# Attention row maxima turned by a Vector 32×32 block transpose instead of a PE transpose and a Scalar copy

A Trainium2 kernel in raw Bass, reviewed for correctness before it was run.

## The reference

~~~python
import numpy as np
import jax
import jax.numpy as jnp
def _softmax(x, axis=-1):
    return jax.nn.softmax(x, axis=axis)
def _gelu(x):
    return jax.nn.gelu(x, approximate=True)
def _silu(x):
    return jax.nn.silu(x)
def _sigmoid(x):
    return jax.nn.sigmoid(x)
def _layernorm(x, axis=-1, eps=1e-05):
    m = jnp.mean(x, axis=axis, keepdims=True)
    v = jnp.var(x, axis=axis, keepdims=True)
    return (x - m) / jnp.sqrt(v + eps)
def _scatter_add(tgt, idx, src, axis=0):
    return tgt.at[idx].add(src)
def _segment_sum(src, seg, n):
    return jax.ops.segment_sum(src, seg, n)
kernel_name = 'mk_seq_preln_d1_jaxref_r8_dae108'
def setup_inputs(seed: int=0):
    np.random.seed(seed)
    _w = jnp.asarray
    def _L0_attn_setup():
        import jax, jax.numpy as jnp
        import numpy as np
        HIDDEN = 512
        HEADS = 32
        D_K = HIDDEN // HEADS
        key = jax.random.key(seed)
        ks = jax.random.split(key, 5)
        scale = 1.0 / np.sqrt(HIDDEN)
        x = jax.random.normal(ks[0], (2, 256, HIDDEN), dtype=jnp.float32)
        w_q = jax.random.uniform(ks[1], (HIDDEN, HIDDEN), jnp.float32, -scale, scale)
        w_k = jax.random.uniform(ks[2], (HIDDEN, HIDDEN), jnp.float32, -scale, scale)
        w_v = jax.random.uniform(ks[3], (HIDDEN, HIDDEN), jnp.float32, -scale, scale)
        w_o = jax.random.uniform(ks[4], (HIDDEN, HIDDEN), jnp.float32, -scale, scale)
        return {'x': x, 'w_q': w_q, 'w_k': w_k, 'w_v': w_v, 'w_o': w_o}
    _L0_attn_in = _L0_attn_setup()
    def _L0_ffn_setup():
        import jax, jax.numpy as jnp
        import numpy as np
        H, F, E, K = (512, 800, 8, 2)
        B, S = (1, 64)
        key = jax.random.key(seed)
        k0, k1, k2, k3, k4 = jax.random.split(key, 5)
        x = jax.random.normal(k0, (B, S, H), dtype=jnp.float32)
        gate_w = jax.random.normal(k1, (E, H), dtype=jnp.float32) * 0.02
        w1 = jax.random.normal(k2, (E, F, H), dtype=jnp.float32) * 0.02
        w3 = jax.random.normal(k3, (E, F, H), dtype=jnp.float32) * 0.02
        w2 = jax.random.normal(k4, (E, H, F), dtype=jnp.float32) * 0.02
        return {'x': x, 'gate_w': gate_w, 'w1': w1, 'w2': w2, 'w3': w3}
    _L0_ffn_in = _L0_ffn_setup()
    _d = {'L0_attn_x': _L0_attn_in['x'], 'L0_attn_w_q': _L0_attn_in['w_q'], 'L0_attn_w_k': _L0_attn_in['w_k'], 'L0_attn_w_v': _L0_attn_in['w_v'], 'L0_attn_w_o': _L0_attn_in['w_o'], 'L0_ffn_gate_w': _L0_ffn_in['gate_w'], 'L0_ffn_w1': _L0_ffn_in['w1'], 'L0_ffn_w2': _L0_ffn_in['w2'], 'L0_ffn_w3': _L0_ffn_in['w3']}
    _x0 = _d['L0_attn_x']
    _d['L0_attn_x'] = jax.random.normal(jax.random.fold_in(jax.random.key(seed), 1), (2, 512, 512), dtype=_x0.dtype)
    del _x0
    return _d
def reference(L0_attn_x, L0_attn_w_q, L0_attn_w_k, L0_attn_w_v, L0_attn_w_o, L0_ffn_gate_w, L0_ffn_w1, L0_ffn_w2, L0_ffn_w3):
    def _L0_attn_ref(x, w_q, w_k, w_v, w_o):
        import jax, jax.numpy as jnp
        import numpy as np
        HIDDEN = 512
        HEADS = 32
        D_K = HIDDEN // HEADS
        B, S, _ = x.shape
        def proj(w):
            y = jnp.einsum('bsd,ed->bse', x, w)
            return y.reshape(B, S, HEADS, D_K).transpose(0, 2, 1, 3)
        q, k, v = (proj(w_q), proj(w_k), proj(w_v))
        scores = jnp.einsum('bhqd,bhkd->bhqk', q, k) / jnp.sqrt(jnp.float32(D_K))
        attn = jax.nn.softmax(scores, axis=-1)
        out = jnp.einsum('bhqk,bhkd->bhqd', attn, v)
        out = out.transpose(0, 2, 1, 3).reshape(B, S, HIDDEN)
        return jnp.einsum('bse,oe->bso', out, w_o)
    def _L0_ffn_ref(x, gate_w, w1, w2, w3):
        import jax, jax.numpy as jnp
        import numpy as np
        H, F, E, K = (512, 800, 8, 2)
        B, S = (1, 64)
        b, s, h = x.shape
        xt = x.reshape(-1, h)
        T = xt.shape[0]
        logits = xt @ gate_w.T
        probs = jax.nn.softmax(logits, axis=-1)
        top_vals, top_idx = jax.lax.top_k(probs, K)
        top_vals = top_vals / jnp.sum(top_vals, axis=-1, keepdims=True)
        w_full = jnp.zeros((T, E), dtype=xt.dtype).at[jnp.arange(T)[:, None], top_idx].add(top_vals)
        h1 = jnp.einsum('th,efh->tef', xt, w1)
        h3 = jnp.einsum('th,efh->tef', xt, w3)
        act = jax.nn.silu(h1) * h3
        expert_out = jnp.einsum('tef,ehf->teh', act, w2)
        y = jnp.einsum('te,teh->th', w_full, expert_out)
        return y.reshape(b, s, h)
    x = L0_attn_x
    x = x + _L0_attn_ref(_layernorm(x, axis=-1), L0_attn_w_q, L0_attn_w_k, L0_attn_w_v, L0_attn_w_o)
    x = x + _L0_ffn_ref(_layernorm(x, axis=-1), L0_ffn_gate_w, L0_ffn_w1, L0_ffn_w2, L0_ffn_w3)
    return x
_drawn_inputs = setup_inputs
def setup_inputs(seed=0):
    import zlib
    import numpy as np
    out = dict(_drawn_inputs(seed))
    spreads = {}
    factors = {'L0_attn_w_q': 5.831,
     'L0_attn_w_k': 4.907,
     'L0_attn_w_v': 3.023,
     'L0_attn_w_o': 3.0,
     'L0_ffn_gate_w': 3.956,
     'L0_ffn_w1': 3.502,
     'L0_ffn_w2': 3.421,
     'L0_ffn_w3': 3.413}
    for name, (base, spread) in spreads.items():
        noise = np.random.default_rng([zlib.crc32(name.encode()), seed]).standard_normal(out[name].shape)
        drawn = base * np.exp(spread * noise) if base else spread * noise
        out[name] = jnp.asarray(drawn.astype(out[name].dtype))
    for name, factor in factors.items():
        out[name] = (out[name] * factor).astype(out[name].dtype)
    return out
~~~

## The kernel before

This version passed the check below.

Parts that the change does not touch are left out, as marked.

~~~python
import concourse.bass as bass
from concourse import mybir
from contextlib import ExitStack
P = 128
B, S, HID = 2, 512, 512
NH, D = 32, 16
T = B * S
NT = T // P
TPB = S // P
HC = HID // P
E, F, TOPK = 8, 800, 2
FC = -(-F // P)
FTAIL = F - (FC - 1) * P
STACK = 3 * FTAIL
GH = 4
NG = B * NH // GH
UNITS = 8
PROD = 3
ROWS = PROD * D
HALF = 64
RING = 4
SUBS = 3
CAP_0 = 2 * P
CAP = 302
STEP = 12
CAP_MORE = 2 * P
CAPS = [CAP_0] + [CAP - STEP * n for n in range(E - 1)]
EXTRA = 7
MT = E + EXTRA
THIRDS = sum(c > 2 * P for c in CAPS)
LAST = E - 1
AHEAD = 28
FILL = {57: (0, 0, 2), 58: (0, 2, 3), 59: (0, 3, 4), 60: (1, 0, 1), 61: (1, 1, 2), 62: (1, 2, 3), 63: (1, 3, 4)}
MORE_AT = SUBS * LAST + 2
NSUB = MORE_AT + 2 * EXTRA
UNIT = 2 * HC * P
TUNIT = 2 * HC * FTAIL
NU = FC
LOADS = ((0, 2), (2, 4), (4, NU))
W13 = (FC - 1) * UNIT + TUNIT
PARTS = 3
EPS = 1e-5
def moe_layer(nc: bass.Bass, x, wq, wk, wv, wo, gw, w13, w2, w2t, out):
# ... lines 44 to 46 left out
    ALU, ACT, AX = mybir.AluOpType, mybir.ActivationFunctionType, mybir.AxisListType
    xn2_dram = nc.dram_tensor("xn2_rows", [1 + T, HID], f32, kind="Internal").ap()
    ctx = ExitStack()
    with ctx:
        def sem(name):
            return ctx.enter_context(nc.semaphore(name))
        def sb(c, name, shape, dt=f32):
            return c.enter_context(nc.sbuf_tensor(name, shape, dt))
        ident = sb(ctx, "ident", [P, P])
        idle_b = sb(ctx, "idle_b", [P, 2 * P], bf16)
        ones_b = sb(ctx, "ones_b", [P, P], bf16)
        before_b = sb(ctx, "before_b", [P, P], bf16)
        stats = sb(ctx, "stats", [P, NT, 6])
        aggr = sb(ctx, "aggr", [P, NT, 2])
        rstd = sb(ctx, "rstd", [P, NT])
        neg_max = sb(ctx, "neg_max", [P, 2, 4 * GH])
        max_rows = sb(ctx, "max_rows", [4 * GH, 2, P], f32r)
        e_of = sb(ctx, "e_of", [P, NT, E])
        e_before = sb(ctx, "e_before", [P, E, E])
        tile_of = sb(ctx, "tile_of", [P, E, E])
        sub_of = sb(ctx, "sub_of", [P, NSUB])
        full_at = sb(ctx, "full_at", [P, E, SUBS])
        key_bias = sb(ctx, "key_bias", [P, E])
        cap_bias = sb(ctx, "cap_bias", [P, E])
        row_of = sb(ctx, "row_of", [P, P])
        tokens_0 = sb(ctx, "tokens_0", [P, NT])
# ... lines 73 to 89 left out
        v_ones = sb(att, "v_ones", [P, NT, NH, D, 2])
        sum_rec = sb(att, "sum_rec", [P, 2, 2 * GH * S // P])
        rec_row = sb(att, "rec_row", [P, S])
        pro = ExitStack()
# ... lines 94 to 101 left out
        k3 = sb(att, "k_stack3", k_shape, f32r)
        qs, ks = (q0, q1, q2, q3), (k0, k1, k2, k3)
        pro = ExitStack()
        x_sb = sb(pro, "x_sb", [P, NT, HID])
# ... lines 106 to 196 left out
        ps4 = ctx.enter_context(nc.psum_tensor("ps4", [P, 4, 512], f32))
        ps2 = ctx.enter_context(nc.psum_tensor("ps2", [P, 2, 512], f32))
        ps_o = ctx.enter_context(nc.psum_tensor("ps_o", [P, 512], f32))
        ps_m = ctx.enter_context(nc.psum_tensor("ps_m", [P, 512], f32))
        banks = [ps4[:, i, :] for i in range(4)] + [ps2[:, i, :] for i in range(2)] + [ps_o[:, :], ps_m[:, :]]
        NB = len(banks)
# ... lines 203 to 262 left out
        N_CONST = 18
# ... lines 264 to 276 left out
        for j in jobs:
            c += j[0] in "tqk"
            d_count.append(c)
        nj = len(jobs) // B
        bank_of = [n % NB for n in range(nj)] + [(0, 1, 2, 6, 3)[n % 5] for n in range(nj - 1)] + [6]
        job_bank = [banks[k] for k in bank_of]
        early = [divmod(n, 4 * TPB) for n in range(8 * TPB)]
        between = [[early.pop(0) for _ in range(count)]
                   for count in (0, 0, 0, 3, 3, 3, 3, 3, 3, 2, 3, 3, 2, 2, 2)]
        def job_read(eng, n):
            if jobs[n][0] in "tqk":
                eng.wait_ge(s_jd, d_count[n])
            eng.wait_ge(s_ja, a_count[n])
        def head_at(g, j, rows):
            at, slot, row = (g // 2) % RING, 2 * (g % 2) + j // 2, HALF * (j % 2)
            return [t[at][row:row + rows, slot, :] for t in (qs, ks)]
        def scores_at(u2):
            pair, par = divmod(u2, 2)
            slot, qt = divmod(pair, TPB)
            return 2 * slot + par, qt, par * 2 * TPB + slot * TPB + qt
        turns = []
        for s in range(-2, NG):
            lead = 2 if s < 0 else 7
            turns += [(s + 2, u2) for u2 in range(lead)]
            turns += [(s + 1, "maxima")] * (s + 1 >= 0)
            turns += [(s + 2, u2) for u2 in range(lead, 4 * TPB)]
        turns = [t for t in turns if t[0] < NG]
        steps, b = [], 0
        for a in range(TPB * (NG - 2)):
            steps.append((a, b))
            b += 1
            if a == AHEAD:
                steps.append((None, b))
                b += 1
        steps += [(None, n) for n in range(b, TPB * (NG + 1))]
        def group_done(a, b):
            if a is not None and a % TPB == 1:
                return a // TPB + 1
            return NG - 1 if b == TPB * (NG - 2) + 1 else None
        turns += [(t, "projection") for t in range(TPB)] + [(t, "router") for t in range(NT)]
        max_banks = [ps2[:, 0, :], ps2[:, 1, :], ps_m[:, :]]
        turn_of = {t: n for n, t in enumerate(turns)}
        def tiles_taken(eng):
            eng.wait_ge(s_slot, 1)
            return eng.value_load(more_i[0:1, 0:1], min_val=0, max_val=EXTRA) + E
        def cap_of(i):
            return CAPS[i] if isinstance(i, int) else CAP_MORE
        def subs_of(i):
# ... lines 325 to 335 left out
        def rows_tiles(i):
            return sum(by_rows(n) for n in range(i)) if isinstance(i, int) else i - THIRDS
        def downs_done(eng, i):
            if not isinstance(i, int) or i and by_rows(i - 1):
                eng.wait_ge(s_last, 2 * rows_tiles(i))
            elif i:
                eng.wait_ge(s_down, HC * thirds(i))
        def y_bank(i, m):
            return ps2[:, m, :] if by_rows(i) else (ps_o[:, :], ps2[:, 0, :], ps2[:, 1, :])[m]
# ... lines 345 to 348 left out
        def rows_bank(i, m):
            return (ps_m[:, :], ps2[:, 0, :], ps2[:, 1, :])[m] if isinstance(i, int) and i == 0 else (
                ps_m[:, :], ps_o[:, :])[m % 2]
        def max_bank(g, what):
            return max_banks[turn_of[g, what] % 3]
        def max_bank_free(eng, g, what):
            n = turn_of[g, what] - 3
            if n >= 0:
                before, what = turns[n]
                if what in ("maxima", "projection", "router"):
                    eng.wait_ge({"maxima": s_mr, "projection": s_res, "router": s_t2e}[what], before + 1)
                else:
                    eng.wait_ge(s_mx, before * 16 + what + 1)
        lg_banks = (ps_o[:, :], ps4[:, 2, :], ps4[:, 3, :])
        block = ctx.enter_context(nc.Block())
        @block.sync
        def _(sp):
            x_t = x.rearrange("(n p) h -> p n h", p=P)
            for half, done in ((0, s_x[0]), (1, s_x_more)):
                at = slice(half * TPB // 2, (half + 1) * TPB // 2)
                sp.dma_start(x_sb[:, at, :], x_t[:, at, :]).then_inc(done, 16)
            wq_c = wq.rearrange("p (c e) -> p c e", c=HC)
            sp.dma_start(w_raw[0][:, :, 0:P], wq_c[:, :, 0:P]).then_inc(s_wq0, 16)
            sp.dma_start(w_raw[0][:, :, P:HID], wq_c[:, :, P:HID]).then_inc(s_w[0], 16)
            for to, w, done in zip(w_raw[1:], (wk, wv), s_w[1:]):
                sp.dma_start(to, w.rearrange("p (c e) -> p c e", c=HC)).then_inc(done, 16)
            sp.dma_start(x_sb[:, TPB:NT, :], x_t[:, TPB:NT, :]).then_inc(s_x[1], 16)
            sp.wait_ge(s_zero, 3)
# ... lines 377 to 379 left out
            def ready(pair):
                if pair != 1:
                    sp.wait_ge(s_ones, min(pair + 1, RING))
                if pair >= RING:
                    sp.wait_ge(s_st, UNITS * (2 * (pair - RING) + 2))
                sp.wait_ge(s_jd, d_count[n_of["k", pair // HC, pair % HC]])
            def stack(pair, pars, kinds):
                at = pair % RING
                for par in pars:
                    for part, (qsrc, ksrc) in enumerate(((q_hi, k_hi), (q_lo, k_hi), (q_hi, k_lo))):
                        dst = slice(HALF * par + D * part, HALF * par + D * (part + 1))
                        for kind in kinds:
                            to, frm = (qs, qsrc) if kind == "q" else (ks, ksrc)
                            sp.dma_start(to[at][dst, :, :].bitcast(f32),
                                         frm[HALF * par:HALF * (par + 1), pair, :].bitcast(f32)).then_inc(s_stack[at], 16)
            for s in range(-4, NG + 2):
                g = s + 1
                if 0 <= g < NG:
                    sp.wait_ge(s_mr, g + 1)
                    for par in range(2):
                        row = HALF * par + ROWS
                        sp.dma_start(qs[(g // 2) % RING][row:row + 1, 2 * (g % 2):2 * (g % 2) + 2, :].bitcast(f32)
                                     .rearrange("a p (t c) -> a (p t) c", c=P),
                                     max_rows[8 * par:8 * par + 8, g % 2, :].bitcast(f32)).then_inc(s_row[g % 4], 16)
                g = s - 2
                if 0 <= g < NG and g % 2 == 1:
                    c = g // 2
                    sp.wait_ge(s_rc, c + 1)
                    if c >= 1:
                        sp.wait_ge(s_sh, c)
                    sp.dma_start(rec_row[0:P:D, :], sum_rec[:, c % 2, :]).then_inc(s_rb, 16)
                g = s - 1
                if 0 <= g < NG:
                    half, c = g % 2, g // 2
                    sp.wait_ge(s_or, g + 1)
                    if c >= 2:
                        sp.wait_ge(s_rb, 16 * (c - 1))
                    sp.dma_start(sum_rec[HALF * half:HALF * (half + 1), c % 2, :],
                                 o_raw[1:P:2 * D, half, :]).then_inc(s_so[half], 16)
                if s in (-4, -3) or s >= 0:
# ... lines 420 to 433 left out
                if 0 <= g < NG:
                    sp.dma_start(o_all[HALF * (g % 2):HALF * (g % 2 + 1), g // 2, :],
                                 o_raw[0:P:2, g % 2, :]).then_inc(s_oc[g % 2], 16)
                if s == 10:
# ... lines 438 to 491 left out
        def _(pool):
            pool.memset(idle_b[:, :], 1.0).then_inc(s_idle, 1)
            pool.memset(ident[:, :], 0.0).then_inc(s_zero, 1)
            pool.memset(before_b[:, :], 1.0).then_inc(s_zero, 1)
            pool.memset(rec_row[:, :], 0.0).then_inc(s_zero, 1)
# ... lines 497 to 541 left out
            for c in range(NG // 2 - 1):
                pool.wait_ge(s_sh, c + 1)
                for done in s_oc:
                    pool.wait_ge(done, 16 * (c + 1))
                pool.tensor_tensor(o_all[:, c, :], o_all[:, c, :], rec_all[:, :], ALU.mult).then_inc(s_on, 1)
                pool.wait_ge(s_on, c + 1)
# ... lines 548 to 573 left out
            def add_rows(i, count):
# ... lines 575 to 577 left out
                for m in range(n):
# ... lines 579 to 581 left out
                    pool.indirect_dma_start(
                        out=out[:, :], out_offset=bass.IndirectOffsetOnAxis(ap=to_now[0:rows, m:m + 1], axis=0),
                        in_=y_sb[0:rows, m, :], in_offset=None, compute_op=ALU.add).then_inc(s_add[m], 16)
            def added(i):
                for m in range(SUBS):
                    count = landed(i, m)
                    if not (isinstance(count, int) and count == 0):
                        pool.wait_ge(s_add[m], 16 * count)
            pool.wait_ge(s_where, 1)
# ... lines 591 to 613 left out
        def _(pe):
# ... lines 615 to 618 left out
            def pv(g, kc):
                if not 0 <= g < NG:
                    return
                pe.wait_ge(s_ex, UNITS * g + 2 * (kc + 1))
                if kc == 0 and g >= 1:
                    pe.wait_ge(s_or, g)
                for j in range(GH):
                    last = pe.matmul(ps_o[32 * j:32 * j + 32, :],
                                     v_ones[:, (g // 8) * TPB + kc, (g % 8) * GH + j, :, :].rearrange("p d o -> p (d o)"),
                                     probs_t[:, kc % 2, j, :], start=(kc == 0), stop=(kc == TPB - 1),
                                     tile_position=(0, 32 * j))
                last.then_inc(s_pv, 1)
            def max_t(g):
                pe.wait_ge(s_mx, 16 * (g + 1))
                max_bank_free(pe, g, "maxima")
                pe.transpose(max_bank(g, "maxima")[0:4 * GH, 0:P], neg_max[:, g % 2, :], ident[:, :]).then_inc(s_mt, 1)
            def key_max(g, u2):
                if g >= NG:
                    return
                j, qt, _ = scores_at(u2)
                q, k = head_at(g, j, ROWS)
                max_bank_free(pe, g, u2)
                pe.matmul(max_bank(g, u2), q[:, qt * P:(qt + 1) * P], k, start=True, stop=True).then_inc(s_sn, 1)
            def scores(g, u):
                if not 0 <= g < NG:
                    return
                n = g * UNITS + u
# ... lines 646 to 648 left out
                for c in range(2):
                    q, k = head_at(g, 2 * half + c, ROWS + 1)
                    last = pe.matmul(ps4[:, 2 * (n % 2) + c, :], k[:, kc * P:(kc + 1) * P], q, start=True, stop=True)
                last.then_inc(s_st, 1)
# ... lines 653 to 684 left out
            for n, (kind, b, i) in enumerate(jobs[:-1]):
# ... lines 686 to 689 left out
                elif n == TPB:
                    keep_warm(job_bank[NB - 1], 6)
                before = [m for m in range(n) if bank_of[m] == bank_of[n]]
                if before:
                    job_read(pe, before[-1])
                o = job_bank[n]
                if kind == "t":
                    pe.wait_ge(s_xn, b * TPB + i + 1)
                    for c in range(HC):
                        last = pe.transpose(o[:, c * P:(c + 1) * P], x_sb[:, b * TPB + i, c * P:(c + 1) * P], ident[:, :])
                else:
                    which = "qkv".index(kind)
# ... lines 702 to 713 left out
                        else:
                            last = three(o, *(t[:, at] for t in w2), *x2, c == 0, c == HC - 1)
                last.then_inc(s_job, 1)
                if n >= nj:
                    if between[n - nj] and (0, 0) == between[n - nj][0]:
                        pe.wait_ge(s_ja, a_count[nj - 1])
                        pe.wait_ge(s_jd, d_count[nj - 1])
                        pe.wait_ge(s_stack[0], 16 * 12)
                    for g, u2 in between[n - nj]:
                        if (g, u2) == (1, 2):
                            max_t(0)
                        key_max(g, u2)
            pe.wait_ge(s_const, N_CONST)
            pe.wait_ge(s_jd, d_count[-1])
            def project(o, t, c0, c1):
                b, qt = divmod(t, TPB)
                pe.wait_ge(s_wol, HC)
                at = slice(qt * P, (qt + 1) * P)
                for c in range(c0, c1):
                    n = b * HC + c
# ... lines 734 to 738 left out
                if c1 == HC:
                    last.then_inc(s_op, 1)
            def projection(t, c0, c1):
                if c0 == 0:
                    max_bank_free(pe, t, "projection")
                project(max_bank(t, "projection"), t, c0, c1)
            for a, b in steps:
                ga, pa = (NG, 0) if a is None else (2 + a // TPB, a % TPB)
                s, p = divmod(b, TPB)
                group, kc = (s - 1, p + 2) if p < 2 else (s, p - 2)
                done = group_done(a, b)
                if ga < NG and pa == 0 and ga % 2 == 0:
                    pe.wait_ge(s_stack[(ga // 2) % RING], 16 * 12 * (ga // 2 // RING + 1))
                if p == 0 and s < NG:
                    pe.wait_ge(s_row[s % 4], 32 * (s // 4 + 1))
                if b == 0:
                    pe.wait_ge(s_ja, a_count[n_of["v", 1, TPB - 3]])
                    v_tail(ps_o[:, :], TPB - 1, 0, HC // 2)
                key_max(ga, 4 * pa)
                key_max(ga, 4 * pa + 1)
                if b == 0:
                    pe.wait_ge(s_ja, a_count[n_of["v", 1, TPB - 2]])
                if b == 1:
                    v_tail(ps_o[:, :], TPB - 1, HC // 2, HC).then_inc(s_job, 1)
                if (group, kc) == (0, 0):
                    pe.wait_ge(s_ja, a_count[-1])
                pv(group, kc)
                key_max(ga, 4 * pa + 2)
                if done is not None:
                    max_t(done)
                scores(s, 2 * p)
                key_max(ga, 4 * pa + 3)
                scores(s, 2 * p + 1)
                if b in FILL:
                    projection(*FILL[b])
            def turned(t):
                pe.wait_ge(s_xn2, t + 1)
                max_bank_free(pe, t, "router")
                o = max_bank(t, "router")
                for c in range(HC):
                    last = pe.transpose(o[:, c * P:(c + 1) * P], xn2[:, t, c * P:(c + 1) * P], ident[:, :])
                last.then_inc(s_t2, 1)
            def chunk_logits(n, t0, t1):
                pe.wait_ge(s_gw, 16)
                pe.wait_ge(s_t2e, t1)
                pe.wait_ge(s_res, TPB + n + 1)
                o = ps4[:, n, 0:(t1 - t0) * P].rearrange("p (t n) -> p t n", t=t1 - t0)
                for c in range(HC):
# ... lines 787 to 789 left out
            def summed(n, t0, t1):
                pe.wait_ge(s_sum, 1)
                pe.wait_ge(s_or, NG)
                if n == 1:
                    pe.wait_ge(s_res, TPB + 3)
                pe.wait_ge(s_partc, n + 1)
                for t in range(t0, t1):
# ... lines 797 to 799 left out
            def logits(t):
                pe.wait_ge(s_t2e, t + 1)
                pe.wait_ge(s_res, NT)
                for c in range(HC):
                    last = pe.matmul(lg_banks[2][:, t * E:(t + 1) * E], xn2T[:, t, c, :], gw_pad[:, c, 0:E],
                                     start=(c == 0), stop=(c == HC - 1))
                return last
            projection(2, 0, HC)
            projection(3, 0, HC)
            pe.wait_ge(s_ex, UNITS * NG)
            project(ps4[:, 0, :], TPB, 0, HC - 1)
# ... lines 811 to 883 left out
            def up(i):
# ... lines 885 to 889 left out
                for u in range(NU):
# ... lines 891 to 902 left out
                    if u < NU - 1:
                        for half, done in ((0, s_ug), (1, s_up)):
# ... lines 905 to 908 left out
                            for c in range(HC if not first or u or half else 0):
                                w = slice(at + (half * HC + c) * wide, at + (half * HC + c + 1) * wide)
                                last = three(ps4[:, pair + half, 0:cap], w13_hi[:, w], w13_lo[:, w], xgT_hi[:, c, 0:cap],
                                             xgT_lo[:, c, 0:cap], c == 0, c == HC - 1)
                            last.then_inc(done, 1)
                    else:
                        pe.wait_ge(s_silu, NU * i + u - 1)
# ... lines 916 to 973 left out
            def step(i):
                up(i)
                follows = isinstance(i, int) and i < LAST
                if by_rows(i):
                    if not (isinstance(i, int) and i == 0):
                        pe.wait_ge(s_ye, subs_ahead(i))
                    if follows:
# ... lines 981 to 995 left out
            pe.wait_ge(s_xg[1], 16)
            for half, done in enumerate((s_xt_0, s_xt)):
                for c in range(2):
                    at = slice((2 * half + c) * P, (2 * half + c + 1) * P)
                    last = pe.transpose(ps2[:, half, c * P:(c + 1) * P], xg[:, 1, at], ident[:, :])
                last.then_inc(done, 1)
            keep_warm(ps4[:, 1, :], 6)
            for i in range(E):
# ... lines 1004 to 1010 left out
        @block.scalar
        def _(a):
            def root(n, t0, t1):
                a.wait_ge(s_var, n)
                a.activation(rstd[:, t0:t1], rstd[:, t0:t1], ACT.Sqrt).then_inc(s_std, 1)
            def weights(which):
                a.wait_ge(s_w[which], 16)
                at = slice(P if which == 0 else 0, HID)
                a.activation(w_hi[which][:, :, at], w_raw[which][:, :, at], ACT.Copy).then_inc(s_wh, 1)
            def maxima(g):
                a.wait_ge(s_mt, g + 1)
                if g >= 2:
                    a.wait_ge(s_row[(g - 2) % 4], 32 * ((g - 2) // 4 + 1))
                a.activation(max_rows[:, g % 2, :], max_bank(g, "maxima")[0:4 * GH, 0:P], ACT.Copy).then_inc(s_mr, 1)
            root(1, 0, 2)
            a.wait_ge(s_wq0, 16)
            a.activation(w_hi[0][:, :, 0:P], w_raw[0][:, :, 0:P], ACT.Copy).then_inc(s_wqh, 1)
            root(2, 2, TPB)
            for n, (kind, b, i) in enumerate(jobs[:-1]):
                o = job_bank[n]
                if (kind, b, i) == ("q", 0, 0):
                    weights(0)
                    weights(1)
# ... lines 1034 to 1036 left out
                if kind == "t":
                    a.activation(xnT_hi[:, :, i * P:(i + 1) * P], o.rearrange("p (c t) -> p c t", c=HC),
                                 ACT.Copy).then_inc(s_ja, 1)
                elif kind == "v":
                    a.activation(v_ones[:, b * TPB + i, :, :, 0], o.rearrange("p (h d) -> p h d", d=D),
                                 ACT.Copy).then_inc(s_ja, 1)
                else:
                    hi = q_hi if kind == "q" else k_hi
                    a.activation(hi[:, b * HC + i, :], o, ACT.Copy).then_inc(s_ja, 1)
                if n >= nj and (1, 2) in between[n - nj]:
                    maxima(0)
            for at, b in steps:
                s, p = divmod(b, TPB)
                if p == 1 and s >= 1:
                    g = s - 1
                    a.wait_ge(s_pv, TPB * (g + 1))
                    if g >= 2:
                        a.wait_ge(s_so[g % 2], 16 * (g // 2))
                        a.wait_ge(s_oc[g % 2], 16 * (g // 2))
                    a.activation(o_raw[:, g % 2, :], ps_o[:, :], ACT.Copy).then_inc(s_or, 1)
                if (s, p) == (0, 1):
                    a.wait_ge(s_job, len(jobs))
                    a.activation(v_ones[:, NT - 1, :, :, 0], ps_o.rearrange("p (h d) -> p h d", d=D),
                                 ACT.Copy).then_inc(s_ja, 1)
                if group_done(at, b) is not None:
                    maxima(group_done(at, b))
                for u in (2 * p, 2 * p + 1):
                    if s < NG:
                        n = s * UNITS + u
                        kc, half = divmod(u, 2)
                        m = s * TPB + kc
                        if m >= 2 and half == 0:
                            a.wait_ge(s_pv, m - 1)
                        a.wait_ge(s_st, n + 1)
                        a.activation(probs_t[:, kc % 2, 2 * half:2 * half + 2, :], ps4[:, 2 * (n % 2):2 * (n % 2) + 2, :],
                                     ACT.Exp, scale=D ** -0.5).then_inc(s_ex, 1)
            def turned(t):
                a.wait_ge(s_t2, t + 1)
                a.activation(xn2T[:, t, :, :], max_bank(t, "router").rearrange("p (c t) -> p c t", c=HC),
                             ACT.Copy).then_inc(s_t2e, 1)
            def parts_out(n, tiles):
                a.wait_ge(s_part, n + 1)
                a.activation(lg_t[:, n, 0:tiles * P], ps4[:, n, 0:tiles * P], ACT.Copy).then_inc(s_partc, 1)
            def split13(i, u):
                first = isinstance(i, int) and i == 0
                a.wait_ge(s_w13[min(u // 2, len(LOADS) - 1)], 16 * (i + 1))
                if not first:
                    a.wait_ge(s_up, NU * (i - 1) + u + 1)
                at = slice(unit_at(u)[0], sum(unit_at(u)))
                if u < NU - 1:
                    a.activation(w13_hi[:, at], w13_sb[:, at], ACT.Copy).then_inc(s_hi13, 1)
                else:
                    a.activation(tail_w[:, :, 0, :], w13_sb[:, at].rearrange("p (c n) -> p c n", c=HC),
                                 ACT.Copy).then_inc(s_hi13, 1)
            root(B + 2, 0, 2)
            a.wait_ge(s_on, NG // 2)
            a.activation(o_hi[:, NG // 2 - 1, :], o_all[:, NG // 2 - 1, :], ACT.Copy).then_inc(s_endh, 1)
            root(B + 3, 2, 3)
            turned(0)
# ... lines 1096 to 1111 left out
            def split2(i, h):
                a.wait_ge(s_w2, 32 * (i + 1))
                downs_done(a, i)
                c = slice(FC // 2, FC) if h else slice(0, FC // 2)
                a.activation(w2_hi[:, c, :], w2_sb[:, c, :], ACT.Copy).then_inc(s_hi2, 1)
            def silu(i, u, cap):
                first = isinstance(i, int) and i == 0
# ... lines 1119 to 1127 left out
                if tail:
                    a.activation(tail_lo[:, 0:cap], ps4[2 * FTAIL:P, 2 * (u % 2), 0:cap], ACT.Copy).then_inc(s_tail_lo, 1)
                    a.wait_ge(s_tail_sum, i + 1)
                    a.activation(gate[FTAIL:2 * FTAIL, u % 2, 0:cap], tail_sum[0:FTAIL, 0:cap],
# ... lines 1132 to 1134 left out
            def inner_hi(i, u, cap):
                a.wait_ge(s_act, NU * i + u + 1)
                downs_done(a, i)
                if u < NU - 1:
                    a.activation(act_hi[:, u, 0:cap], act[:, u % 2, 0:cap], ACT.Copy).then_inc(s_ah, 1)
                else:
                    at = slice(FTAIL, 2 * FTAIL)
                    a.activation(act_hi[0:FTAIL, u, 0:cap], act[at, u % 2, 0:cap], ACT.Copy)
                    a.activation(act_hi[at, u, 0:cap], act[at, u % 2, 0:cap], ACT.Copy).then_inc(s_ah, 1)
            def rows_hi(i, m):
                a.wait_ge(s_xt, subs_ahead(i) + m + 1)
# ... lines 1146 to 1148 left out
                a.activation(xgT_hi[:, :, m * P:m * P + rows],
                             rows_bank(i, m).rearrange("p (c t) -> p c t", c=HC)[:, :, 0:rows],
                             ACT.Copy).then_inc(s_xh, 1)
            def hidden_out(i, h):
                a.wait_ge(s_down, HC * thirds(i) + h + 1)
# ... lines 1154 to 1157 left out
                cap = cap_of(i)
                a.activation(yT[:, h, 0:cap], ps2[:, h % 2, 0:cap], ACT.Copy).then_inc(s_yt, 1)
            def y_out(i, m):
                if by_rows(i):
# ... lines 1162 to 1205 left out
            for half, (ready, done) in enumerate(((s_xt_0, s_xh_0), (s_xt, s_xh))):
                a.wait_ge(ready, half + 1)
                a.activation(xgT_hi[:, 2 * half:2 * half + 2, P:2 * P],
                             ps2[:, half, 0:2 * P].rearrange("p (c t) -> p c t", c=2), ACT.Copy).then_inc(done, 1)
            for i in range(E):
                step(i)
# ... lines 1212 to 1220 left out
        def _(v):
# ... lines 1222 to 1230 left out
            def variance(t0, t1):
                for t in range(t0, t1):
                    ins = v.bn_aggr(aggr[:, t, :], stats[:, t, :])
                link(ins)
                v.tensor_scalar(rstd[:, t0:t1], aggr[:, t0:t1, 1], EPS, None, ALU.add).then_inc(s_var, 1)
            def scaled(to, x, t0, t1, done):
                norms[0] += 1
                v.wait_ge(s_std, norms[0])
                link(v.reciprocal(rstd[:, t0:t1], rstd[:, t0:t1]))
                for t in range(t0, t1):
                    v.tensor_scalar(to[:, t, :], x[:, t, :], aggr[:, t, 0:1], rstd[:, t:t + 1],
                                    ALU.subtract, ALU.mult).then_inc(done, 1)
            def weights(which):
                v.wait_ge(s_wh, which + 1)
                at = slice(P if which == 0 else 0, HID)
                v.tensor_tensor(w_lo[which][:, :, at], w_raw[which][:, :, at], w_hi[which][:, :, at].bitcast(f32),
                                ALU.subtract).then_inc(s_wl, 1)
            def maximum(g, u2):
                _, _, col = scores_at(u2)
                v.wait_ge(s_sn, g * 16 + u2 + 1)
                v.tensor_reduce(neg_max[:, g % 2, col:col + 1], max_bank(g, u2), AX.X, ALU.max,
                                negate=True).then_inc(s_mx, 1)
            v.wait_ge(s_x[0], 16)
            spread(x_sb, 0, 2)
            variance(0, 2)
            v.wait_ge(s_x_more, 16)
            spread(x_sb, 2, TPB)
            variance(2, TPB)
            scaled(x_sb, x_sb, 0, 2, s_xn)
            scaled(x_sb, x_sb, 2, TPB, s_xn)
            v.wait_ge(s_wqh, 1)
            v.tensor_tensor(w_lo[0][:, :, 0:P], w_raw[0][:, :, 0:P], w_hi[0][:, :, 0:P].bitcast(f32),
                            ALU.subtract).then_inc(s_wql, 1)
            for n, (kind, b, i) in enumerate(jobs[:-1]):
# ... lines 1265 to 1276 left out
                                    xnT_hi[:, :, at].bitcast(f32), ALU.subtract).then_inc(s_jd, 1)
                elif kind in "qk":
                    hi, lo = (q_hi, q_lo) if kind == "q" else (k_hi, k_lo)
                    v.wait_ge(s_ja, a_count[n])
                    v.tensor_tensor(lo[:, b * HC + i, :], job_bank[n], hi[:, b * HC + i, :].bitcast(f32),
                                    ALU.subtract).then_inc(s_jd, 1)
                if n >= nj:
                    for g, u2 in between[n - nj]:
                        maximum(g, u2)
            def residual(t):
                v.wait_ge(s_x[t // TPB], 32)
                v.wait_ge(s_op, t + 1)
                o = max_bank(t, "projection") if t < TPB else ps4[:, t % TPB, :]
                v.tensor_tensor(x1[:, t, :], o, x1[:, t, :], ALU.add).then_inc(s_res, 1)
            def spread_x1(t0, t1):
                v.wait_ge(s_res, t1)
                spread(x1, t0, t1)
                variance(t0, t1)
            for s in range(0, NG + 2):
                ga = s + 2
                if ga < NG:
                    v.wait_ge(s_mt, ga - 1)
                for u2 in range(16):
                    if ga < NG:
                        maximum(ga, u2)
                    g = s - 2
                    c = g // 2
                    if u2 == 1 and g >= 0:
                        if g % 2 == 1:
                            for done in s_so:
                                v.wait_ge(done, 16 * (c + 1))
                            v.reciprocal(sum_rec[:, c % 2, :], sum_rec[:, c % 2, :]).then_inc(s_rc, 1)
                        if s == NG - 1:
                            residual(0)
                            v.tensor_reduce(chunk_sum[:, :], ident[:, :].rearrange("p (c k) -> p c k", c=HC)[:, :, 0:E]
                                            .rearrange("p c e -> p e c"), AX.X, ALU.max).then_inc(s_sum, 1)
                        elif s == NG:
                            residual(1)
                            spread_x1(0, 2)
                        elif s == NG + 1:
                            scaled(xn2, x1, 0, 2, s_xn2)
                            residual(2)
                    if u2 == 11 and g >= 0 and g % 2 == 1:
                        v.wait_ge(s_rb, 16 * (c + 1))
                        if c >= 1:
                            v.wait_ge(s_on, c)
                        v.stream_shuffle(rec_all[:, :], rec_row[:, :], [0] * D + [D] * D).then_inc(s_sh, 1)
            v.wait_ge(s_sh, NG // 2)
            for done in s_oc:
                v.wait_ge(done, 16 * (NG // 2))
            v.tensor_tensor(o_all[:, NG // 2 - 1, :], o_all[:, NG // 2 - 1, :], rec_all[:, :],
                            ALU.mult).then_inc(s_on, 1)
# ... lines 1329 to 1339 left out
            def split13(i, u):
                v.wait_ge(s_hi13, NU * i + u + 1)
                if not (isinstance(i, int) and i == 0):
                    v.wait_ge(s_up, NU * (i - 1) + u + 1)
                at = slice(unit_at(u)[0], sum(unit_at(u)))
# ... lines 1345 to 1411 left out
            def experts_of_tiles():
# ... lines 1413 to 1421 left out
                link(v.tensor_tensor(new_f[:, 1:MT], tile_f[:, 1:MT], tile_f[:, 0:MT - 1], ALU.subtract))
                v.tensor_scalar(new_i[:, :], new_f[:, :], 0.0, None, ALU.not_equal).then_inc(s_slot, 1)
            def subs_hot():
                subs = sub_of[:, :].unsqueeze(1).broadcast_to([P, NT, NSUB])
# ... lines 1426 to 1544 left out
            for half, (ready, done) in enumerate(((s_xh_0, s_xl_0), (s_xh, s_xl))):
                v.wait_ge(ready, half + 1)
                at = xgT_lo[:, 2 * half:2 * half + 2, P:2 * P]
                v.tensor_tensor(at, ps2[:, half, 0:2 * P].rearrange("p (c t) -> p c t", c=2),
                                xgT_hi[:, 2 * half:2 * half + 2, P:2 * P].bitcast(f32), ALU.subtract).then_inc(done, 1)
            split13(0, 1)
            tokens_of(0)
# ... lines 1552 to 1563 left out
def kernel(L0_attn_x, L0_attn_w_q, L0_attn_w_k, L0_attn_w_v, L0_attn_w_o,
# ... lines 1565 to 1594 left out
    args = [nc.dram_tensor(k, a.shape, mybir.dt.from_np(a.dtype), kind="ExternalInput").ap() for k, a in arrays.items()]
    args.append(nc.dram_tensor("out", (T + SUBS * P, HID), mybir.dt.float32, kind="ExternalOutput").ap())
# ... lines 1597 to 1600 left out
~~~

## The change

The change takes the per-group transpose of the negated score maxima off the Tensor and Scalar engines. `neg_max` holds two groups of 16 columns, exactly 32, so one Vector block transpose per group turns them within each 32-partition block into `max_rows`. Four DMAs per group, one per block of 32 queries, then place the rows in the query stacks. The "maxima" turns leave the rotation of the three score banks, which frees PE and PSUM time.

~~~diff
--- before.py
+++ after.py
@@ -17,8 +17,9 @@
 UNITS = 8
 PROD = 3
 ROWS = PROD * D
 HALF = 64
+BLOCK = 32
 RING = 4
 SUBS = 3
 CAP_0 = 2 * P
 CAP = 302
@@ -58,10 +59,10 @@
         before_b = sb(ctx, "before_b", [P, P], bf16)
         stats = sb(ctx, "stats", [P, NT, 6])
         aggr = sb(ctx, "aggr", [P, NT, 2])
         rstd = sb(ctx, "rstd", [P, NT])
-        neg_max = sb(ctx, "neg_max", [P, 2, 4 * GH])
-        max_rows = sb(ctx, "max_rows", [4 * GH, 2, P], f32r)
+        neg_max = sb(ctx, "neg_max", [P, 2, 4 * GH], f32r)
+        max_rows = sb(ctx, "max_rows", [P, 2, BLOCK], f32r)
         e_of = sb(ctx, "e_of", [P, NT, E])
         e_before = sb(ctx, "e_before", [P, E, E])
         tile_of = sb(ctx, "tile_of", [P, E, E])
         sub_of = sb(ctx, "sub_of", [P, NSUB])
@@ -295,12 +296,9 @@
             slot, qt = divmod(pair, TPB)
             return 2 * slot + par, qt, par * 2 * TPB + slot * TPB + qt
         turns = []
         for s in range(-2, NG):
-            lead = 2 if s < 0 else 7
-            turns += [(s + 2, u2) for u2 in range(lead)]
-            turns += [(s + 1, "maxima")] * (s + 1 >= 0)
-            turns += [(s + 2, u2) for u2 in range(lead, 4 * TPB)]
+            turns += [(s + 2, u2) for u2 in range(4 * TPB)]
         turns = [t for t in turns if t[0] < NG]
         steps, b = [], 0
         for a in range(TPB * (NG - 2)):
             steps.append((a, b))
@@ -308,12 +306,8 @@
             if a == AHEAD:
                 steps.append((None, b))
                 b += 1
         steps += [(None, n) for n in range(b, TPB * (NG + 1))]
-        def group_done(a, b):
-            if a is not None and a % TPB == 1:
-                return a // TPB + 1
-            return NG - 1 if b == TPB * (NG - 2) + 1 else None
         turns += [(t, "projection") for t in range(TPB)] + [(t, "router") for t in range(NT)]
         max_banks = [ps2[:, 0, :], ps2[:, 1, :], ps_m[:, :]]
         turn_of = {t: n for n, t in enumerate(turns)}
         def tiles_taken(eng):
@@ -354,10 +348,10 @@
         def max_bank_free(eng, g, what):
             n = turn_of[g, what] - 3
             if n >= 0:
                 before, what = turns[n]
-                if what in ("maxima", "projection", "router"):
-                    eng.wait_ge({"maxima": s_mr, "projection": s_res, "router": s_t2e}[what], before + 1)
+                if what in ("projection", "router"):
+                    eng.wait_ge({"projection": s_res, "router": s_t2e}[what], before + 1)
                 else:
                     eng.wait_ge(s_mx, before * 16 + what + 1)
         lg_banks = (ps_o[:, :], ps4[:, 2, :], ps4[:, 3, :])
         block = ctx.enter_context(nc.Block())
@@ -394,14 +388,14 @@
                                          frm[HALF * par:HALF * (par + 1), pair, :].bitcast(f32)).then_inc(s_stack[at], 16)
             for s in range(-4, NG + 2):
                 g = s + 1
                 if 0 <= g < NG:
-                    sp.wait_ge(s_mr, g + 1)
-                    for par in range(2):
-                        row = HALF * par + ROWS
-                        sp.dma_start(qs[(g // 2) % RING][row:row + 1, 2 * (g % 2):2 * (g % 2) + 2, :].bitcast(f32)
-                                     .rearrange("a p (t c) -> a (p t) c", c=P),
-                                     max_rows[8 * par:8 * par + 8, g % 2, :].bitcast(f32)).then_inc(s_row[g % 4], 16)
+                    sp.wait_ge(s_mt, g + 1)
+                    for n in range(P // BLOCK):
+                        at = BLOCK * n + 4 * GH * (g % 2)
+                        sp.dma_start(qs[(g // 2) % RING][ROWS:ROWS + HALF + 1:HALF, 2 * (g % 2):2 * (g % 2) + 2, :]
+                                     .bitcast(f32).rearrange("a p (t c) -> a (p t) c", c=P)[:, :, BLOCK * n:BLOCK * (n + 1)],
+                                     max_rows[at:at + 4 * GH, g % 2, :].bitcast(f32)).then_inc(s_row[g % 4], 16)
                 g = s - 2
                 if 0 <= g < NG and g % 2 == 1:
                     c = g // 2
                     sp.wait_ge(s_rc, c + 1)
@@ -627,12 +621,8 @@
                                      v_ones[:, (g // 8) * TPB + kc, (g % 8) * GH + j, :, :].rearrange("p d o -> p (d o)"),
                                      probs_t[:, kc % 2, j, :], start=(kc == 0), stop=(kc == TPB - 1),
                                      tile_position=(0, 32 * j))
                 last.then_inc(s_pv, 1)
-            def max_t(g):
-                pe.wait_ge(s_mx, 16 * (g + 1))
-                max_bank_free(pe, g, "maxima")
-                pe.transpose(max_bank(g, "maxima")[0:4 * GH, 0:P], neg_max[:, g % 2, :], ident[:, :]).then_inc(s_mt, 1)
             def key_max(g, u2):
                 if g >= NG:
                     return
                 j, qt, _ = scores_at(u2)
@@ -719,10 +709,8 @@
                         pe.wait_ge(s_ja, a_count[nj - 1])
                         pe.wait_ge(s_jd, d_count[nj - 1])
                         pe.wait_ge(s_stack[0], 16 * 12)
                     for g, u2 in between[n - nj]:
-                        if (g, u2) == (1, 2):
-                            max_t(0)
                         key_max(g, u2)
             pe.wait_ge(s_const, N_CONST)
             pe.wait_ge(s_jd, d_count[-1])
             def project(o, t, c0, c1):
@@ -745,13 +733,12 @@
             for a, b in steps:
                 ga, pa = (NG, 0) if a is None else (2 + a // TPB, a % TPB)
                 s, p = divmod(b, TPB)
                 group, kc = (s - 1, p + 2) if p < 2 else (s, p - 2)
-                done = group_done(a, b)
                 if ga < NG and pa == 0 and ga % 2 == 0:
                     pe.wait_ge(s_stack[(ga // 2) % RING], 16 * 12 * (ga // 2 // RING + 1))
                 if p == 0 and s < NG:
-                    pe.wait_ge(s_row[s % 4], 32 * (s // 4 + 1))
+                    pe.wait_ge(s_row[s % 4], 64 * (s // 4 + 1))
                 if b == 0:
                     pe.wait_ge(s_ja, a_count[n_of["v", 1, TPB - 3]])
                     v_tail(ps_o[:, :], TPB - 1, 0, HC // 2)
                 key_max(ga, 4 * pa)
@@ -763,10 +750,8 @@
                 if (group, kc) == (0, 0):
                     pe.wait_ge(s_ja, a_count[-1])
                 pv(group, kc)
                 key_max(ga, 4 * pa + 2)
-                if done is not None:
-                    max_t(done)
                 scores(s, 2 * p)
                 key_max(ga, 4 * pa + 3)
                 scores(s, 2 * p + 1)
                 if b in FILL:
@@ -1016,13 +1001,8 @@
             def weights(which):
                 a.wait_ge(s_w[which], 16)
                 at = slice(P if which == 0 else 0, HID)
                 a.activation(w_hi[which][:, :, at], w_raw[which][:, :, at], ACT.Copy).then_inc(s_wh, 1)
-            def maxima(g):
-                a.wait_ge(s_mt, g + 1)
-                if g >= 2:
-                    a.wait_ge(s_row[(g - 2) % 4], 32 * ((g - 2) // 4 + 1))
-                a.activation(max_rows[:, g % 2, :], max_bank(g, "maxima")[0:4 * GH, 0:P], ACT.Copy).then_inc(s_mr, 1)
             root(1, 0, 2)
             a.wait_ge(s_wq0, 16)
             a.activation(w_hi[0][:, :, 0:P], w_raw[0][:, :, 0:P], ACT.Copy).then_inc(s_wqh, 1)
             root(2, 2, TPB)
@@ -1042,10 +1022,8 @@
                                  ACT.Copy).then_inc(s_ja, 1)
                 else:
                     hi = q_hi if kind == "q" else k_hi
                     a.activation(hi[:, b * HC + i, :], o, ACT.Copy).then_inc(s_ja, 1)
-                if n >= nj and (1, 2) in between[n - nj]:
-                    maxima(0)
             for at, b in steps:
                 s, p = divmod(b, TPB)
                 if p == 1 and s >= 1:
                     g = s - 1
@@ -1057,10 +1035,8 @@
                 if (s, p) == (0, 1):
                     a.wait_ge(s_job, len(jobs))
                     a.activation(v_ones[:, NT - 1, :, :, 0], ps_o.rearrange("p (h d) -> p h d", d=D),
                                  ACT.Copy).then_inc(s_ja, 1)
-                if group_done(at, b) is not None:
-                    maxima(group_done(at, b))
                 for u in (2 * p, 2 * p + 1):
                     if s < NG:
                         n = s * UNITS + u
                         kc, half = divmod(u, 2)
@@ -1249,8 +1225,13 @@
                 _, _, col = scores_at(u2)
                 v.wait_ge(s_sn, g * 16 + u2 + 1)
                 v.tensor_reduce(neg_max[:, g % 2, col:col + 1], max_bank(g, u2), AX.X, ALU.max,
                                 negate=True).then_inc(s_mx, 1)
+            def maxima_turned(g):
+                v.wait_ge(s_mx, 16 * (g + 1))
+                if g >= 2:
+                    v.wait_ge(s_row[(g - 2) % 4], 64 * ((g - 2) // 4 + 1))
+                v.transpose(max_rows[:, g % 2, :].bitcast(f32), neg_max[:, :, :].bitcast(f32).rearrange("p g c -> p (g c)")).then_inc(s_mt, 1)
             v.wait_ge(s_x[0], 16)
             spread(x_sb, 0, 2)
             variance(0, 2)
             v.wait_ge(s_x_more, 16)
@@ -1282,8 +1263,10 @@
                                     ALU.subtract).then_inc(s_jd, 1)
                 if n >= nj:
                     for g, u2 in between[n - nj]:
                         maximum(g, u2)
+                        if (g, u2) == (1, 1):
+                            maxima_turned(0)
             def residual(t):
                 v.wait_ge(s_x[t // TPB], 32)
                 v.wait_ge(s_op, t + 1)
                 o = max_bank(t, "projection") if t < TPB else ps4[:, t % TPB, :]
@@ -1298,8 +1281,10 @@
                     v.wait_ge(s_mt, ga - 1)
                 for u2 in range(16):
                     if ga < NG:
                         maximum(ga, u2)
+                    if u2 == 1 and ga <= NG:
+                        maxima_turned(ga - 1)
                     g = s - 2
                     c = g // 2
                     if u2 == 1 and g >= 0:
                         if g % 2 == 1:
~~~

## The check

The check is the build for the chip, then a run in the instruction-level simulator with its race detector on. The run must end, and the outputs must be finite and agree with the reference within bounds. The ways it can end:

A. it passes
B. a data race: two accesses to the same memory (SBUF, PSUM or DRAM) that nothing orders, a PSUM bank conflict among them
C. a semaphore race: a wait that different increments can meet, or an increment or clear that is not ordered with a wait and can change what the wait sees
D. deadlock or hang: instructions wait on each other for ever, whether the build finds the cycle, the simulator stops, or the run times out
E. NaN or inf turns up in an output or on the way
F. wrong values: finite, but they differ from the reference by more than the check allows
G. a read of memory that was never written or still holds another tile's data, or an access out of bounds
H. the build refuses the kernel: no space, an operand or instruction that the hardware rules do not allow, or a check of the builder such as low-precision accumulation
I. the chip stops the program with an error

## The review, before the run

**Layout.** `v.transpose` over the [128, 32] view gives `max_rows[32n + 16*(g%2) + col, g%2, j] = neg_max[32n + j, g%2, col]`. The DMA starts at `at = BLOCK * n + 4 * GH * (g % 2)` and takes 16 rows. `col` is `par*8 + slot*4 + qt`. The destination `[48:113:64]`, rearranged to [2, 8, 128] and cut to 32 columns, walks par, then slot and qt, in that order. This is correct. The shapes [2, 8, 32] and [16, 32] differ, but the passing kernel already copies [4, 512] into [64, 32] for `sum_rec`.

**Semaphore counts.**
- `s_row`: four DMAs of 16 make 64 per group. PE waits `64 * (s // 4 + 1)` and Vector waits `64 * ((g - 2) // 4 + 1)`. Safe.
- Group g+4 cannot add to the same `s_row` early, because `maxima_turned(g + 2)` has already waited for group g.
- `s_mt`: one increment per group. Group 0 comes in `between`; groups 1 to 15 come at `u2 == 1` with `ga <= NG`. That makes 16, as SP's `wait_ge(s_mt, g + 1)` needs.

**Deadlock.** Group g is turned after `maximum(g+1, 1)`. PE issues its matmul at b = 4(g-1), or one step later past `AHEAD`, before the `s_row` wait at b = 4g. PE has also passed the `s_row` wait for group g-1 by then, so Vector's wait on group g-2 is met. No cycle found.

**Bank rotation.** The list shrinks from 272 to 256 score turns. `max_bank` and `max_bank_free` use the same list, so every visible user follows. Projection 0 moves to `ps2[:, 1, :]` and router 0 to `ps_m`. A hidden reader that assumes the old rotation cannot be excluded.

**max_rows reuse.** The `s_row` wait for group g-2 orders the DMA reads before the overwrite. Safe.

**neg_max, the place that deserves the least trust.** The old PE transpose read only `neg_max[:, g % 2, :]`. The new one reads `neg_max[:, :, :]`, both halves. It is issued after `maximum(g+1, 0)` and `maximum(g+1, 1)`, which write columns 0 and 8 of the other half.

The only guard is `v.wait_ge(s_mx, 16 * (g + 1))`. For g = 0 that is 16, met by `maximum(0, 15)`. The two writes of group 1 are increments 17 and 18, and nothing waits for them. In `maximum(1, 1)` the wait on `s_sn` leads back through `max_bank_free` only to turn 14, (0, 14).

So the transpose reads bytes that two earlier Vector instructions may still be writing. The Trainium skill page "VectorE: DVE Perf Modes" says that program order and the drain do not make a same-engine read-after-write safe. The kernel treats it so elsewhere: `link(v.reciprocal(...))`, `link(ins)` after `bn_aggr`, and this function's own `s_mx` wait. That those columns land in rows no DMA reads does not remove the overlapping access. It recurs for groups 0 to 14; only group 15 has no later maxima in flight.

**Uninitialised bytes.** At `maxima_turned(0)` the other 14 columns of half 1 have never been written, and the change adds no memset of `neg_max`. The simulator fills never-written memory with NaN. If the read were let through, it would land in `max_rows` rows 32n+16 to 32n+31 of half 0, which no DMA reads, so the outputs would stay finite. A per-instruction check could still stop at the same transpose. The memset of `rec_row` ahead of `stream_shuffle` suggests such reads matter.

**Dtypes and numerics.** `neg_max` becomes f32r, so rounding moves from the Scalar copy to `tensor_reduce`. The transpose and DMAs carry bits as f32. The subtracted maximum cancels in the softmax. A builder objection to an f32r reduce output is possible but unlikely for a max.

For the read after these two writes, the fix would wait `16 * (g + 1) + 2` where later maxima are in flight and clear `neg_max` once, or turn before the next group's first maximum.

Chances: A 0.13, B 0.51, C 0.02, D 0.03, E 0.14, F 0.03, G 0.10, H 0.03, I 0.01.

Forecast: B

## The result

The version failed with a data race.

~~~text
RaceCondition: Single-core race (core 0)
READ(neg_max) without proper synchronization with prior op WRITE(neg_max) which is DVE instruction #72, but this READ is only synchronized with DVE instructions through #71.
Prior Instruction I-7502 : DVE TensorReduce wait:S[s_sn]>=17 out=[dt.float32r@neg_max_set+16:[[32, 128], [1, 1]]] in=[dt.float32@ps2_set+512:[[1024, 128], [1, 512]]] op=AluOpType.max axis=AxisListType.X negate=True  update:S[s_mx]++1
Current Instruction I-7506 : DVE StreamTranspose wait:S[s_mx]>=16 out=[dt.float32@max_rows_set:[[64, 128], [1, 32]]] in=[dt.float32@neg_max_set:[[32, 128], [1, 32]]]  update:S[s_mt]++1
~~~

## The repair

A later version passed the same check. Against the failing version:

~~~diff
--- before.py
+++ after.py
@@ -54,19 +54,19 @@
         def sb(c, name, shape, dt=f32):
             return c.enter_context(nc.sbuf_tensor(name, shape, dt))
         ident = sb(ctx, "ident", [P, P])
         idle_b = sb(ctx, "idle_b", [P, 2 * P], bf16)
         ones_b = sb(ctx, "ones_b", [P, P], bf16)
         before_b = sb(ctx, "before_b", [P, P], bf16)
         stats = sb(ctx, "stats", [P, NT, 6])
         aggr = sb(ctx, "aggr", [P, NT, 2])
         rstd = sb(ctx, "rstd", [P, NT])
-        neg_max = sb(ctx, "neg_max", [P, 2, 4 * GH], f32r)
+        neg_max = sb(ctx, "neg_max", [P, 2, BLOCK], f32r)
         max_rows = sb(ctx, "max_rows", [P, 2, BLOCK], f32r)
         e_of = sb(ctx, "e_of", [P, NT, E])
         e_before = sb(ctx, "e_before", [P, E, E])
         tile_of = sb(ctx, "tile_of", [P, E, E])
         sub_of = sb(ctx, "sub_of", [P, NSUB])
         full_at = sb(ctx, "full_at", [P, E, SUBS])
         key_bias = sb(ctx, "key_bias", [P, E])
         cap_bias = sb(ctx, "cap_bias", [P, E])
         row_of = sb(ctx, "row_of", [P, P])
@@ -220,19 +220,19 @@
         s_job = sem("s_job")
         s_ja = sem("s_ja")
         s_jd = sem("s_jd")
         s_stack = [sem(f"s_stack{r}") for r in range(RING)]
         s_row = [sem(f"s_row{r}") for r in range(4)]
         s_ones = sem("s_ones")
         s_sn = sem("s_sn")
         s_mx = sem("s_mx")
         s_mt = sem("s_mt")
-        s_mr = sem("s_mr")
+        s_pad = sem("s_pad")
         s_st = sem("s_st")
         s_ex = sem("s_ex")
         s_pv = sem("s_pv")
         s_or = sem("s_or")
         s_so = [sem(f"s_so{r}") for r in range(2)]
         s_rc = sem("s_rc")
         s_rb = sem("s_rb")
         s_sh = sem("s_sh")
         s_on = sem("s_on")
@@ -385,19 +385,19 @@
                         for kind in kinds:
                             to, frm = (qs, qsrc) if kind == "q" else (ks, ksrc)
                             sp.dma_start(to[at][dst, :, :].bitcast(f32),
                                          frm[HALF * par:HALF * (par + 1), pair, :].bitcast(f32)).then_inc(s_stack[at], 16)
             for s in range(-4, NG + 2):
                 g = s + 1
                 if 0 <= g < NG:
                     sp.wait_ge(s_mt, g + 1)
                     for n in range(P // BLOCK):
-                        at = BLOCK * n + 4 * GH * (g % 2)
+                        at = BLOCK * n
                         sp.dma_start(qs[(g // 2) % RING][ROWS:ROWS + HALF + 1:HALF, 2 * (g % 2):2 * (g % 2) + 2, :]
                                      .bitcast(f32).rearrange("a p (t c) -> a (p t) c", c=P)[:, :, BLOCK * n:BLOCK * (n + 1)],
                                      max_rows[at:at + 4 * GH, g % 2, :].bitcast(f32)).then_inc(s_row[g % 4], 16)
                 g = s - 2
                 if 0 <= g < NG and g % 2 == 1:
                     c = g // 2
                     sp.wait_ge(s_rc, c + 1)
                     if c >= 1:
                         sp.wait_ge(s_sh, c)
@@ -482,18 +482,19 @@
                     ahead(i)
             for m in range(SUBS):
                 sp.wait_ge(s_add[m], 16 * landed(E, m))
         @block.gpsimd
         def _(pool):
             pool.memset(idle_b[:, :], 1.0).then_inc(s_idle, 1)
             pool.memset(ident[:, :], 0.0).then_inc(s_zero, 1)
             pool.memset(before_b[:, :], 1.0).then_inc(s_zero, 1)
             pool.memset(rec_row[:, :], 0.0).then_inc(s_zero, 1)
+            pool.memset(neg_max[:, :, 4 * GH:].bitcast(f32), 0.0).then_inc(s_pad, 1)
             pool.wait_ge(s_zero, 3)
             pool.affine_select(out=ident[:, :], in_=ident[:, :], compare_op=ALU.not_equal, fill=1.0,
                                base=0, pattern=[[-1, P]], channel_multiplier=1).then_inc(s_const, 1)
             pool.affine_select(out=before_b[:, :], in_=before_b[:, :], compare_op=ALU.is_gt, fill=0.0,
                                base=0, pattern=[[1, P]], channel_multiplier=-1).then_inc(s_const, 1)
             pool.memset(ones_b[:, :], 1.0).then_inc(s_const, 1)
             pool.wait_ge(s_xn, TPB)
             pool.memset(v_ones[:, :, :, :, 1], 1.0).then_inc(s_const, 1)
             def prepare(r):
@@ -1222,21 +1223,23 @@
                 v.tensor_tensor(w_lo[which][:, :, at], w_raw[which][:, :, at], w_hi[which][:, :, at].bitcast(f32),
                                 ALU.subtract).then_inc(s_wl, 1)
             def maximum(g, u2):
                 _, _, col = scores_at(u2)
                 v.wait_ge(s_sn, g * 16 + u2 + 1)
                 v.tensor_reduce(neg_max[:, g % 2, col:col + 1], max_bank(g, u2), AX.X, ALU.max,
                                 negate=True).then_inc(s_mx, 1)
             def maxima_turned(g):
                 v.wait_ge(s_mx, 16 * (g + 1))
+                if g == 0:
+                    v.wait_ge(s_pad, 1)
                 if g >= 2:
                     v.wait_ge(s_row[(g - 2) % 4], 64 * ((g - 2) // 4 + 1))
-                v.transpose(max_rows[:, g % 2, :].bitcast(f32), neg_max[:, :, :].bitcast(f32).rearrange("p g c -> p (g c)")).then_inc(s_mt, 1)
+                v.transpose(max_rows[:, g % 2, :].bitcast(f32), neg_max[:, g % 2, :].bitcast(f32)).then_inc(s_mt, 1)
             v.wait_ge(s_x[0], 16)
             spread(x_sb, 0, 2)
             variance(0, 2)
             v.wait_ge(s_x_more, 16)
             spread(x_sb, 2, TPB)
             variance(2, TPB)
             scaled(x_sb, x_sb, 0, 2, s_xn)
             scaled(x_sb, x_sb, 2, TPB, s_xn)
             v.wait_ge(s_wqh, 1)
~~~

## Which parts matter

Each of these was run through the same check:

- only the part of the repair at lines 63 to 63 (from `neg_max = sb(ctx, "neg_max", [P, 2, 4 * GH], f32r)`) of the failing version: was refused by the build ("AssertionError: transpose free size mismatch: AP[0] has 32 elements per partition, AP[1] has 64 elements per partition /   line 1582, in kernel: moe_layer(nc, *args) /   line 1196, in moe_layer: @block.vector")
- the repair without its part at lines 63 to 63 (from `neg_max = sb(ctx, "neg_max", [P, 2, 4 * GH], f32r)`) of the failing version: was refused by the build ("AssertionError: Memset output 0 (neg_max) has a count below 1 in its access pattern [[32, 128], [16, 2], [1, 0]] ([step, count] per dimension): it is an empty slice. Skip the instruction when the slice is empty (on trn2 a count of 0 can hang the engine's next instruction) /   line 1585, in kernel: moe_layer(nc, *args) /   line 485, in moe_layer: @block.gpsimd")
- the repair without its part at lines 394 to 394 (from `at = BLOCK * n + 4 * GH * (g % 2)`) of the failing version: produced NaN or inf ("NonfiniteError: dt.float32@ps4_set:[[2048, 128], [1, 1024]]_acted has 194 nonfinite elements, 0.14801025390625%")
- the repair without its part at lines 491 to 491 (from `pool.wait_ge(s_zero, 3)`) of the failing version: deadlocked ("DeadlockException: Deadlock detected! / simulate(): machine quiescent with 33 timeline(s) still parked — deadlock: /   core 0 I-1078: parked on SemWait { wait: SyncWait { sync_type: semaphore, id: 129, ant_name: Some("s_job"), wait_mode: sem_ge_imm, wait_value: Some(28), wait_reg: None }, receive_overhead_ns: 35 }")
- the repair without its part at lines 1231 to 1233 (from `if g >= 2:`) of the failing version: was refused by the build ("AssertionError: transpose free size mismatch: AP[0] has 32 elements per partition, AP[1] has 64 elements per partition /   line 1583, in kernel: moe_layer(nc, *args) /   line 1197, in moe_layer: @block.vector")
- only the part of the repair at lines 229 to 229 (from `s_mr = sem("s_mr")`) of the failing version: failed with a data race, as before

## Why

**The fault.** `neg_max` was `[P, 2, 4 * GH]`: 16 columns for even groups and 16 for odd ones. `maxima_turned(g)` transposes `neg_max[:, :, :]`, all 32 columns, but for `neg_max` waits only with `v.wait_ge(s_mx, 16 * (g + 1))`. It is placed after `maximum(g + 1, 1)`, by `if (g, u2) == (1, 1)` and by `if u2 == 1 and ga <= NG`.

For g = 0 the wait is for 16, met by `maximum(0, 15)`. `maximum(1, 0)` waits for `s_sn` at 16 + 0 + 1 = 17 and writes column 0 of half 1, offset 16. That is the tool's prior instruction: `wait:S[s_sn]>=17`, output `neg_max_set+16`. Its `s_mx` increment is the 17th, which nothing awaits before the transpose.

The current instruction is the transpose with `wait:S[s_mx]>=16` over `[[32, 128], [1, 32]]`, ordered only through DVE instruction #71. The write is #72. `maximum(1, 1)`, increment 18, is unordered in the same way, and the placement repeats for groups 1 to 14. The run stopped at the first.

**What removes it.** Each half gets its own 32 columns, `[P, 2, BLOCK]`, and the transpose reads `neg_max[:, g % 2, :]`. The 16 maxima it reads belong to group g, so `16 * (g + 1)` covers them. The writes of group g+1 fall in the other half. The overlap is gone, so this is a cure and not a silenced check.

The width and the transpose operand need each other. The width alone, and the repair without its transpose part, were both refused with 32 against 64 elements. The repair without the width was refused for an empty memset slice.

**What follows from the new layout.**
- `at = BLOCK * n` is needed because every group now lands in rows 0 to 15 of a block. Without it odd groups send the turned padding, zeros, as their maxima. That run gave 194 nonfinite elements in `ps4_set…_acted`, which fits an `Exp` of unshifted scores.
- The Pool memset carries the only `s_pad` increment. Without it Vector stops at `v.wait_ge(s_pad, 1)` after `maximum(1, 1)`, and the run deadlocked. The wait on `s_job` for 28 that the tool names lies downstream of that stop.
- Replacing `s_mr` by `s_pad` alone left the race as before.

**Not settled.** The deadlock shows that wait and increment belong together, not that the padding must be cleared. The failing version also read 14 never-written columns at g = 0; no run shows whether the simulator would have refused that. Nor is it shown whether the later `maximum(g + 1, 2)`, which overwrites bytes the old transpose read, would have been reported.

## On a chip

By the code, probably no wrong output: the columns that may be stale turn into the 16 rows of each block that the DMA for group g does not take. The kind of hazard is real: the Trainium skill's page "VectorE: DVE Perf Modes" reports stale same-engine reads between consecutive Vector operations without a semaphore on trn2, and `maximum(1, 1)` stands directly before the transpose. One Vector operation in between, as after the reported `maximum(1, 0)`, removed the staleness in that page's measurements. No chip run is shown.

## The review in hindsight

The review forecast B and found the exact pair. The deciding step was comparing the transpose's full operand `neg_max[:, :, :]` with its wait: "The two writes of group 1 are increments 17 and 18, and nothing waits for them." It also checked that `s_sn` in `maximum(1, 1)` leads back only to turn 14, so no indirect ordering saved it. The tool's `s_mx>=16` is the wait the review named, and its `s_sn>=17` marks `maximum(1, 0)`, whose `s_mx` increment is the review's 17.

One weakness is in the proposed fix. Waiting for `16 * (g + 1) + 2` would order the two writes before the read, but the transpose would still read the half that `maximum(g + 1, 2)` writes next, with no wait on `s_mt` between them. The review did not discuss that reverse order. The alternative, turning before the next group's first maximum, would at group 0 read a half 1 that was never written unless it is also cleared, which its wording leaves open, and the next group's maxima would again overwrite bytes that the transpose reads, with no wait on `s_mt` that covers it. Neither was run. The repair that passed separates the halves instead.

## What to carry to other kernels

When an operand is widened to fill a fixed block size, recount every write to the added bytes against the wait, even if their results are thrown away: the race detector goes by the bytes accessed, not by which results are used. Program order on the Vector engine does not by itself order a read after a write; it takes an explicit drain, or a wait whose semaphore value covers the last write to any byte read. Padding each buffer to the block size and narrowing the operand to that one buffer keeps the in-flight neighbour out of it, but the downstream offsets must move with the layout, and any new wait needs its increment.
